# A change to a kernel

A Trainium2 kernel in raw Bass. Each change is traced through the code before it is run; then its result is given, and at the end why.

## The inputs

The reference program's inputs, by name, type and shape:

~~~text
x: float32 [12500, 256]
src: int32 [200000]
dst: int32 [200000]
L0_gnn_W: float32 [256, 512]
L0_gnn_b: float32 [256]
L0_ffn_router_w: float32 [8, 256]
L0_ffn_w1: float32 [8, 256, 256]
L0_ffn_b1: float32 [8, 256]
L0_ffn_w2: float32 [8, 256, 256]
L0_ffn_b2: float32 [8, 256]
~~~

## The kernel

This version passes the check below. Parts that the changes do not touch are left out, as marked.

~~~python
import concourse.bass as bass
from concourse import mybir
from concourse.alu_op_type import AluOpType as ALU
from contextlib import ExitStack
P = 128
N = 12500
D = 256
E = 8
EDGES = 200000
T = (N + P - 1) // P
TAIL = N - (T - 1) * P
NP = T * P
CH = 125
NCH = EDGES // CH
GC = 32
NG = NCH // GC
BITS = 7
EXP0 = 16
POW0 = 4 * 6
GA = 6
H1, H2 = 4, 25
TP = H1 * H2
assert TP >= T
KEY = 16384
B = 7
NB = T // B
XT = 256
RB = 14
R = 1 << RB
assert R >= NP + XT
NT = (2 * NP + E * (XT - 1)) // XT + 1
DUMMY = NT - 2 * NP // XT
ROWS = E * R + DUMMY * XT
SCALE = 64.0
EPS = 1e-5
class Count:
    def __init__(self, eng, sem):
        self.eng, self.sem, self.base, self.n = eng, sem, 0, 0
    def start(self, base):
        self.base, self.n = base, 0
    def done(self, instruction):
        instruction.then_inc(self.sem, 1)
        self.n += 1
    def settle(self):
        self.eng.wait_ge(self.sem, self.base + self.n)
def gnn_moe(nc, x, src_cols, edge_rows, wg, bg, rw, w1, b1, w2, b2, out):
    f32, f16, bf16, i32, u16, u8 = (mybir.dt.float32, mybir.dt.float16, mybir.dt.bfloat16, mybir.dt.int32, mybir.dt.uint16,
                               mybir.dt.uint8)
    ACT = mybir.ActivationFunctionType
    AX = mybir.AxisListType
    ds = bass.ds
    SIZE = {f32: 4, i32: 4, f16: 2, bf16: 2, u16: 2}
    agg_rows = nc.dram_tensor("agg_rows", [NP + P, D], f32).ap()
    tok_rows = nc.dram_tensor("tok_rows", [ROWS, 2 * D], f16).ap()
    y_rows = nc.dram_tensor("y_rows", [NT * XT, D], f32).ap()
    ctx = ExitStack()
    with ctx:
        def sb(name, shape, dt):
            return ctx.enter_context(nc.sbuf_tensor(name, shape, dt))
        def sem(name):
            return ctx.enter_context(nc.semaphore(name))
        xs = sb("xs", [P, T, D], f32)
# ... lines 63 to 65 left out
        rws = sb("rws", [P, 2, E], f32)
        b1s = sb("b1s", [P, E, 2], f32)
# ... lines 68 to 71 left out
        rstd = sb("rstd", [P, T], f32)
        nmr = sb("nmr", [P, T], f32)
# ... lines 74 to 83 left out
        comb = sb("comb", [P, 2, T], f32)
# ... lines 85 to 87 left out
        pow2 = sb("pow2", [P, NG], i32)
# ... lines 89 to 106 left out
        arena = sb("arena", [P, arena_bytes], u8)
        class Arena:
            def __init__(self):
                self.at = 0
            def take(self, shape, dt):
                n = SIZE[dt]
                for s in shape[1:]:
                    n *= s
                a = arena[0:shape[0], self.at:self.at + n].bitcast(dt)
                self.at += (n + 31) // 32 * 32
                assert self.at <= arena_bytes, self.at
                names = "abcd"[:len(shape) - 1]
                if len(names) > 1:
                    a = a.rearrange(f"p ({' '.join(names)}) -> p {' '.join(names)}",
                                    **{k: s for k, s in zip(names, shape[1:])})
                return a
# ... lines 123 to 136 left out
        vbuf = one.take([P, NG, T], u16)
# ... lines 138 to 160 left out
        t32 = three.take([P, B, D], f32)
# ... lines 162 to 181 left out
        which = four.take([P, 2 * T], i32)
# ... lines 183 to 187 left out
        bank = [ctx.enter_context(nc.psum_tensor(f"bank{i}", [P, 512], f32)) for i in range(8)]
        s_src, s_small, s_wg = sem("s_src"), sem("s_small"), sem("s_wg")
# ... lines 190 to 192 left out
        zeroed, iota_ready, consts_ready = sem("zeroed"), sem("iota_ready"), sem("consts_ready")
        pool_done, vec_done = sem("pool_done"), sem("vec_done")
        passed, turn = sem("passed"), sem("turn")
        std_ready, ln_ready, var_ready = sem("std_ready"), sem("ln_ready"), sem("var_ready")
        onehots_ready, onehots_used, last_ready, last_taken = (sem("onehots_ready"), sem("onehots_used"),
                                                               sem("last_ready"), sem("last_taken"))
# ... lines 199 to 204 left out
        cid_ready, scaled, x32_ready = sem("cid_ready"), sem("scaled"), sem("x32_ready")
# ... lines 206 to 209 left out
        pg_full = [sem("pg_full0"), sem("pg_full1")]
        pg_used = sem("pg_used")
# ... lines 212 to 226 left out
        out_ready, s_out = sem("out_ready"), sem("s_out")
        block = ctx.enter_context(nc.Block())
        x_chunk = T // len(s_x)
        def tokens(a, t, n):
            return a[ds(t * P, n * P), :].rearrange("(s p) d -> p s d", p=P)
        @block.sync
        def _(sp):
            sp.dma_start(srcs, src_cols).then_inc(s_src, 16)
            sp.dma_start(bgs[:, :], bg.rearrange("(a d) -> a d", a=1).broadcast_to([P, D])).then_inc(s_small, 16)
            sp.dma_start(wgf, wg).then_inc(s_wg, 16)
            for c in range(len(s_x)):
                n = x_chunk if c < len(s_x) - 1 else x_chunk - 1
                sp.dma_start(xs[:, c * x_chunk:c * x_chunk + n, :], tokens(x, c * x_chunk, n)).then_inc(s_x[c], 16)
            sp.wait_ge(zeroed, 1)
            sp.dma_start(xs[0:TAIL, T - 1, :], x[(T - 1) * P:N, :]).then_inc(s_x[-1], 16)
            sp.dma_start(rws[:, :, :].rearrange("p a e -> p (a e)"), rw).then_inc(s_small, 16)
            sp.dma_start(b1s[:, :, :].rearrange("p a e -> p (a e)"), b1).then_inc(s_small, 16)
            sp.wait_ge(s_small, 48)
            sp.dma_start(agg_rows[NP:NP + P, :], bgs[:, :]).then_inc(s_brow, 16)
            sp.wait_ge(zt_ready, 1)
            for j in range(DUMMY):
                sp.dma_start(tok_rows[E * R + j * XT:E * R + (j + 1) * XT, :].rearrange("(h p) d -> p h d", p=P),
                             zt[:, :, :]).then_inc(dummies_stored, 16)
            sp.wait_ge(brow_zeroed, 1)
            sp.wait_ge(bparts_ready, 1)
            for n in range(3):
                sp.dma_start(brow[n:n + 1, :], bpart[:, n, :]).then_inc(s_brows, 16)
            def load_weight(w, e, c):
                sp.dma_start(wst[:, c, :], w[ds(e, 1), c * P:(c + 1) * P, :].rearrange("e k f -> k (e f)")
                             ).then_inc(s_wst[c], 16)
            def store_agg(i):
                for k in range(2):
                    sp.wait_ge(agg_copied, 2 * i + k + 1)
                    sp.dma_start(agg_rows[ds((2 * i + k) * P, P), :], pb[:, k, :]).then_inc(agg_stored[k], 16)
            def store_and_load(i, c, w, e):
                store_agg(i)
                sp.wait_ge(w_prep, i + 1)
                load_weight(w, e, c)
# ... lines 265 to 281 left out
            for k in range(2):
                sp.wait_ge(scattered[k], 16 * 2 * B * (NB // 2))
            for e in range(E):
                row = sp.value_load(zrow[0:1, e:e + 1], min_val=0, max_val=E * R - XT)
# ... lines 286 to 289 left out
            def load_tile(j, k):
                row = sp.value_load(tab[0:1, 1, ds(j, 1)], min_val=0, max_val=ROWS - XT)
                sp.dma_start(xd[:, k, :, :],
                             tok_rows[ds(row, XT), :].rearrange("(h p) d -> p h d", p=P)).then_inc(xd_full[k], 16)
            def store_tile(j, k):
                sp.wait_ge(y_taken, j + 1)
                sp.dma_start(y_rows[ds(j * XT, XT), :].rearrange("(h p) d -> p h d", p=P),
                             yb[:, k, :, :]).then_inc(y_stored[k], 16)
# ... lines 298 to 312 left out
            with sp.Fori(0, NB - 1) as b:
                sp.wait_ge(out_ready, b + 1)
                sp.dma_start(tokens(out, b * B, B), xs[:, ds(b * B, B), :]).then_inc(s_out, 16)
            sp.wait_ge(out_ready, NB)
            sp.dma_start(tokens(out, (NB - 1) * B, B - 1), xs[:, (NB - 1) * B:T - 1, :]).then_inc(s_out, 16)
            sp.dma_start(out[(T - 1) * P:N, :], xs[0:TAIL, T - 1, :]).then_inc(s_out, 16)
            sp.wait_ge(s_out, 16 * (NB + 1))
        @block.gpsimd
        def _(pool):
            did = Count(pool, pool_done)
            gp = nc.gpsimd
            gp.iota(iota, [[1, P], [0, 2]], 0, 0, allow_small_or_imprecise_dtypes=True).then_inc(iota_ready, 1)
            gp.memset(brow, 0.0).then_inc(brow_zeroed, 1)
            for j in range(GC):
                gp.memset(weigh[:, j // 2, :, j % 2], 2.0 ** (BITS * j + EXP0 - 127)).then_inc(iota_ready, 1)
            gp.memset(zt[:, :, :], 0.0).then_inc(zt_ready, 1)
            gp.memset(onesh, 1.0).then_inc(consts_ready, 1)
            did.done(gp.iota(pow2[:, :].bitcast(f32), [[1, NG]], POW0 // 4, 0, allow_small_or_imprecise_dtypes=True))
            gp.memset(xs[:, T - 1, :], 0.0).then_inc(zeroed, 1)
            gp.memset(one8[:, :], 1.0).then_inc(consts_ready, 1)
            gp.memset(zcol[:, :], 0.0).then_inc(consts_ready, 1)
            gp.memset(eps[:, :], EPS).then_inc(iota_ready, 1)
            gp.iota(nid[:, :], [[P, T]], 0, 1, allow_small_or_imprecise_dtypes=True).then_inc(consts_ready, 1)
            did.done(gp.memset(ident[:, :], 0.0))
            did.done(gp.memset(identh[:, :], 0.0))
            did.settle()
            gp.tensor_scalar(pow2[:, :], pow2[:, :].bitcast(f32), float(4 << 23), None, ALU.mult).then_inc(consts_ready, 1)
            for m in (ident, identh):
                gp.affine_select(out=m[:, :], in_=m[:, :], compare_op=ALU.not_equal, fill=1.0, base=0,
                                 pattern=[[-1, P]], channel_multiplier=1).then_inc(consts_ready, 1)
            def prepare_weight(ws, e, m, c, base):
                did.start(base)
                pool.wait_ge(s_wst[c], 16 * m + 16)
                pool.sem_inc(turn, 1)
                did.done(gp.tensor_scalar(wst[:, c, :], wst[:, c, :], SCALE, None, ALU.mult))
                did.settle()
                high, low = (ws[:, n, ds(e, 1), c, :].rearrange("p e f -> p (e f)") for n in range(2))
                did.done(gp.tensor_copy(high, wst[:, c, :]))
                did.settle()
                gp.tensor_tensor(low, wst[:, c, :], high, ALU.subtract).then_inc(w_prep, 1)
            def low_tokens(i, first):
                for k in range(2):
                    pool.wait_ge(x32_ready, 2 * i + k + 1)
                    if not first:
                        pool.wait_ge(g_ready, 2 * i + k - 1)
                    gp.tensor_tensor(xl[:, k, :], x32[:, k, :], xh[:, k, :], ALU.subtract).then_inc(xl_ready, 1)
            def add_self(i):
                for k in range(2):
                    pool.wait_ge(self_copied, 2 * i + k + 1)
                    xt_ = xs[:, ds(2 * i + k, 1), :].rearrange("p a d -> p (a d)")
                    gp.tensor_tensor(xt_, xt_, sf[:, k, :], ALU.add).then_inc(self_added, 1)
            gp.iota(kcode, [[KEY, CH]], KEY, 0, allow_small_or_imprecise_dtypes=True).then_inc(consts3_ready, 1)
            did.done(gp.memset(tri, 1.0))
# ... lines 366 to 371 left out
            gp.affine_select(out=tri, in_=tri, compare_op=ALU.is_gt, fill=0.0, base=0,
                             pattern=[[1, P]], channel_multiplier=-1).then_inc(consts3_ready, 1)
            pool.wait_ge(s_small, 48)
            low_tokens(0, True)
            before_w = did.n
# ... lines 377 to 388 left out
            def gather_edges(b, k):
                pool.wait_ge(cid_ready, b + 2)
                pool.sem_inc(turn, 1)
                for s in range(B):
                    gp.indirect_dma_start(er[:, k, s, :], None, edge_rows,
                                          bass.IndirectOffsetOnAxis(cst[:, k, s:s + 1], 0)).then_inc(er_full[k], 16)
# ... lines 395 to 400 left out
            pool.wait_ge(s_brow, 16)
            def gather_agg(b, k):
                pool.wait_ge(pidx_ready, b + 1)
                pool.sem_inc(turn, 1)
                for s in range(B):
                    gp.indirect_dma_start(pg[:, k, s, :], None, agg_rows,
                                          bass.IndirectOffsetOnAxis(pidx[:, k, s:s + 1], 0)).then_inc(pg_full[k], 16)
            def scatter_tokens(b, k):
                pool.wait_ge(sidx_ready, b + 1)
                pool.sem_inc(turn, 1)
                for s in range(B):
                    for r in range(2):
                        gp.indirect_dma_start(tok_rows, bass.IndirectOffsetOnAxis(sidx[:, k, r, s:s + 1], 0),
                                              thl[:, k, s, :], None).then_inc(scattered[k], 16)
            gather_agg(0, 0)
            with pool.Fori(0, NB // 2 - 1) as i:
                gather_agg(2 * i + 1, 1)
                scatter_tokens(2 * i, 0)
                gather_agg(2 * i + 2, 0)
                scatter_tokens(2 * i + 1, 1)
            gather_agg(NB - 1, 1)
            scatter_tokens(NB - 2, 0)
            scatter_tokens(NB - 1, 1)
            pool.wait_ge(experts_done, 1)
            def gather_results(b, k):
                pool.wait_ge(yidx_ready, b + 1)
                pool.sem_inc(turn, 1)
                for s in range(B):
                    for r in range(2):
                        gp.indirect_dma_start(yg[:, k, r, s, :], None, y_rows,
                                              bass.IndirectOffsetOnAxis(yidx[:, k, r, s:s + 1], 0)
                                              ).then_inc(yg_full[k], 16)
            with pool.Fori(0, NB // 2) as i:
                for k in range(2):
                    gather_results(2 * i + k, k)
        @block.scalar
        def _(act):
            sc = nc.scalar
            act.wait_ge(var_ready, 1)
            act.wait_ge(iota_ready, 2 + GC)
            sc.activation(rstd[:, :], mv[:, :, 1], ACT.Sqrt, bias=eps[:, :]).then_inc(std_ready, 1)
            act.wait_ge(ln_ready, 1)
            act.wait_ge(s_brows, 48)
            def normalise(i):
                for k in range(2):
                    t = 2 * i + k
                    sc.activation(xn[:, k, :], xs[:, ds(t, 1), :].rearrange("p a d -> p (a d)"), ACT.Identity,
                                  bias=nmr[:, ds(t, 1)], scale=rstd[:, ds(t, 1)]).then_inc(xn_ready, 1)
            def take_transposed(i, first):
                for k in range(2):
                    act.wait_ge(xt_ready, 2 * i + k + 1)
                    sc.activation(xh[:, k, :], bank[k][:, 0:D], ACT.Copy).then_inc(xh_ready, 1)
                    if not first:
                        act.wait_ge(xl_ready, 2 * i + k - 1)
                    sc.activation(x32[:, k, :], bank[k][:, 0:D], ACT.Copy).then_inc(x32_ready, 1)
            def take_products(i, k, first):
                act.wait_ge(g_ready, 2 * i + k + 1)
                if not first:
                    act.wait_ge(agg_stored[k], 16 * i)
                sc.activation(pb[:, k, :], bank[5 + k][:, 0:D], ACT.Copy, scale=1.0 / SCALE).then_inc(agg_copied, 1)
                if not first:
                    act.wait_ge(self_added, 2 * i + k - 1)
                sc.activation(sf[:, k, :], bank[2 + k][:, 0:D], ACT.Copy, scale=1.0 / SCALE).then_inc(self_copied, 1)
            def scale_group(g):
                act.wait_ge(last_taken, g + 1)
                v = vbuf[:, ds(g, 1), :].rearrange("p a t -> p (a t)")
                sc.activation(v.bitcast(bf16), v, ACT.Copy, scale=pow2[:, ds(g, 1)].bitcast(f32)).then_inc(scaled, 1)
            def pair_step(i, first, ahead):
                take_products(i, 0, first)
                if ahead:
                    act.wait_ge(xt_ready, 2 * i + 4)
                    normalise(i + 2)
                take_products(i, 1, first)
                take_transposed(i + 1, False)
                scale_group(i)
            normalise(0)
            take_transposed(0, True)
            normalise(1)
            pair_step(0, True, True)
            with act.Fori(1, T // 2 - 2) as i:
                pair_step(i, False, True)
            pair_step(T // 2 - 2, False, False)
            take_products(T // 2 - 1, 0, False)
            take_products(T // 2 - 1, 1, False)
            for g in range(T // 2 - 1, NG):
                scale_group(g)
            def token_batch(b, k):
                act.wait_ge(var_ready, b + 2)
                sc.activation(rstd[:, ds(b * B, B)], mv[:, ds(b * B, B), 1], ACT.Sqrt,
                              bias=eps[:, :]).then_inc(std_ready, 1)
                act.wait_ge(ln_ready, b + 2)
                for s in range(B):
                    t = b * B + s
                    sc.activation(t32[:, s, :], xs[:, ds(t, 1), :].rearrange("p a d -> p (a d)"), ACT.Identity,
                                  bias=nmr[:, ds(t, 1)], scale=rstd[:, ds(t, 1)]).then_inc(t_ready, 1)
                for s in range(B):
                    act.wait_ge(tt_ready, b * B + s + 1)
                    sc.activation(tT[:, s % 2, :], bank[s % 2][:, 0:D], ACT.Copy).then_inc(ttc_ready, 1)
                act.wait_ge(ldiff_ready, b + 1)
                sc.activation(lex, lg, ACT.Exp).then_inc(lexp_ready, 1)
            with act.Fori(0, NB // 2) as i:
                for k in range(2):
                    token_batch(2 * i + k, k)
            act.wait_ge(tab_ready, 1)
            def take_tokens(j, k, first):
                act.wait_ge(xt4_ready, j + 1)
                if not first:
                    act.wait_ge(h_ready, j - 1)
                sc.activation(xT[:, k, 0, :, :].rearrange("p a b -> p (a b)"),
                              bank[k][:, :].bitcast(f16)[:, 0:2 * XT], ACT.Copy).then_inc(xt4_hi, 1)
            def hidden(j, k, first):
                e = act.value_load(tab[0:1, 0, ds(j, 1)], min_val=0, max_val=E - 1)
                act.wait_ge(h_ready, j + 1)
                if not first:
                    act.wait_ge(hl_ready, j - 1)
                for c in range(2):
                    last = sc.activation(h32[:, k, c, :], bank[2 + k][:, c * XT:(c + 1) * XT], ACT.Gelu,
                                         bias=b1s[:, ds(e, 1), c], scale=1.0 / SCALE)
                last.then_inc(gelu_ready, 1)
            def step_of_two(i, first):
                for k in range(2):
                    take_tokens(2 * i + k + 2, k, False)
                    hidden(2 * i + k + 1, 1 - k, first and k == 0)
# ... lines 524 to 531 left out
        def _(pe):
            mm = nc.tensor.matmul
            pe.wait_ge(consts_ready, 7)
            def group_of_chunks(g, k, first):
                pe.wait_ge(onehots_ready, g + 1)
                if not first:
                    pe.wait_ge(last_taken, g)
                for c in range(GC):
                    last = mm(bank[4][:, 0:TP], oh_lo[:, k, c // 2, :, c % 2], oh_hi[:, c // 2, :, c % 2],
                              start=(c == 0), stop=(c == GC - 1))
                last.then_inc(onehots_used, 1)
            def node_linear(i, k, first):
                pe.wait_ge(xh_ready, 2 * i + k + 1)
                pe.wait_ge(xl_ready, 2 * i + k + 1)
                if not first:
                    pe.wait_ge(self_copied, 2 * i + k - 1)
                    pe.wait_ge(agg_copied, 2 * i + k - 1)
                n = 0
                for c in range(2):
                    for a, w in ((xh, 0), (xh, 1), (xl, 0)):
                        for to, half in ((bank[2 + k], 0), (bank[5 + k], 1)):
                            mm(to[:, 0:D], a[:, k, c * P:(c + 1) * P], wgs[:, w, c, half * D:(half + 1) * D],
                               start=(n == 0), stop=(n == 5 and half == 0))
                        n += 1
                mm(bank[5 + k][:, 0:D], onesh, brow, start=False, stop=True).then_inc(g_ready, 1)
            def node_transposes(i, first):
                for k in range(2):
                    pe.wait_ge(xn_ready, 2 * i + k + 1)
                    if not first:
                        pe.wait_ge(x32_ready, 2 * i + k - 1)
                    for c in range(2):
                        last = nc.tensor.transpose(bank[k][:, c * P:(c + 1) * P], xn[:, k, c * P:(c + 1) * P],
                                                   ident[:, :])
                    last.then_inc(xt_ready, 1)
            def pair_step(i, first):
                node_transposes(i + 1, False)
                node_linear(i, 0, first)
                node_linear(i, 1, first)
# ... lines 570 to 572 left out
            node_transposes(0, True)
            pair_step(0, True)
            group_of_chunks(GA, 0, False)
            pair_step(1, False)
            group_of_chunks(GA + 1, 1, False)
            with pe.Fori(1, (NG - GA) // 2) as i:
                for u in range(2):
                    pair_step(2 * i + u, False)
                    group_of_chunks(2 * i + GA + u, u, False)
            with pe.Fori(NG - GA, T // 2 - 1) as i:
                pair_step(i, False)
            node_linear(T // 2 - 1, 0, False)
            node_linear(T // 2 - 1, 1, False)
            pe.wait_ge(consts3_ready, 7)
            def token_batch(b, k, first):
                for s in range(B + 1):
                    if s < B:
                        pe.wait_ge(t_ready, b * B + s + 1)
                        if not (first and s < 2):
                            pe.wait_ge(ttc_ready, b * B + s - 1)
                        for c in range(2):
                            last = nc.tensor.transpose(bank[s % 2][:, c * P:(c + 1) * P],
                                                       t32[:, s, c * P:(c + 1) * P], ident[:, :])
                        last.then_inc(tt_ready, 1)
                    if s >= 1:
                        q = s - 1
                        pe.wait_ge(ttc_ready, b * B + q + 1)
                        for c in range(2):
                            last = mm(bank[2][:, q * E:(q + 1) * E], tT[:, q % 2, c * P:(c + 1) * P], rws[:, c, :],
                                      start=(c == 0), stop=(c == 1))
                last.then_inc(lg_ready, 1)
                pe.wait_ge(msk_ready, b + 1)
                places = bank[3][:, 0:(B + 1) * E]
                mm(places, tri, msk.rearrange("p a e -> p (a e)"), start=True, stop=False)
                for s in range(B):
                    n = B - s
                    last = mm(bank[3][:, (s + 1) * E:(B + 1) * E].rearrange("p (a e) -> p a e", e=E), ones,
                              msk[:, s:s + 1, :].broadcast_to([P, n, E]), start=False, stop=(s == B - 1))
                last.then_inc(pos_ready, 1)
            token_batch(0, 0, True)
            token_batch(1, 1, False)
            with pe.Fori(1, NB // 2) as i:
                for k in range(2):
                    token_batch(2 * i + k, k, False)
            pe.wait_ge(tab_ready, 1)
            pe.wait_ge(w_prep, 4 * E)
            def tile_in(i, k, j, first):
                pe.wait_ge(xd_full[k], 16 * i + 16)
                if not first:
                    pe.wait_ge(xt4_hi, j - 1)
                    pe.wait_ge(xt4_lo, j - 1)
                for w in range(2):
                    flip = bank[k + 6 * w][:, :].bitcast(f16)
                    for c in range(2):
                        for h in range(2):
                            at = c * XT + h * P
                            last = nc.tensor.transpose(flip[:, at:at + P],
                                                       xd[:, k, h, w * D + c * P:w * D + (c + 1) * P], identh[:, :])
                last.then_inc(xt4_ready, 1)
            def expert_of(j):
                return pe.value_load(tab[0:1, 0, ds(j, 1)], min_val=0, max_val=E - 1)
# ... lines 634 to 661 left out
            def step_of_two(i, first):
                e = [expert_of(2 * i), expert_of(2 * i + 1), expert_of(2 * i + 2)]
                for k in range(2):
                    j = 2 * i + k
                    tile_in(i + 1, k, j + 2, False)
                    tile_hidden(j + 1, 1 - k, e[k + 1], first and k == 0)
                    tile_out(j, k, e[k], first)
# ... lines 669 to 679 left out
        def _(dve):
            ve = nc.vector
            did = Count(dve, vec_done)
            def step(instruction):
                did.done(instruction)
                did.settle()
# ... lines 686 to 692 left out
            did.done(ve.scalar_tensor_tensor(hi2, part, -float(H2), srcs, ALU.mult, ALU.add))
            dve.wait_ge(s_small, 48)
            step(ve.tensor_scalar(brest, bgs[0:1, :], SCALE, None, ALU.mult))
            for n in range(3):
# ... lines 697 to 708 left out
            def layer_statistics(b):
                for s in range(B):
                    did.done(ve.bn_stats(bst3[:, s, :], xs[:, ds(b * B + s, 1), :].rearrange("p a d -> p (a d)")))
                did.settle()
                dve.sem_inc(passed, 1)
                for s in range(B):
                    did.done(ve.bn_aggr(mvb[:, s, :], bst3[:, s, :]))
                did.settle()
                did.done(ve.tensor_copy(mv[:, ds(b * B, B), :], mvb[:, :, :]))
            dve.wait_ge(iota_ready, 2 + GC)
            dve.wait_ge(consts_ready, 7)
            def pairs(table, g):
                return table[:, ds(g * GC, GC)].rearrange("p (c q) -> p c q", q=2).unsqueeze(2)
            def low_onehots(g, k, first):
                if not first:
                    dve.wait_ge(onehots_used, g - 1)
                ve.tensor_tensor(oh_lo[:, k, :, :, :], iota[0:CH, :, :].unsqueeze(1).broadcast_to([CH, GC // 2, P, 2]),
                                 pairs(lo7, g).broadcast_to([CH, GC // 2, P, 2]), ALU.is_equal)
# ... lines 727 to 742 left out
            def take_group(g):
                dve.wait_ge(onehots_used, g + 1)
                sums = bank[4][:, 0:T].bitcast(u16).rearrange("p (t h) -> p t h", h=2)
                ve.tensor_scalar(vbuf[:, ds(g, 1), :].rearrange("p a t -> p (a t)"), sums[:, :, 1], 7, None,
                                  ALU.logical_shift_right).then_inc(last_taken, 1)
            def group(g, k, first, base):
                did.start(base)
                low_onehots(g, k, isinstance(g, int) and g < 2)
                if not first:
                    take_group(g - 1)
                high_onehots(g, first)
            per = 2 * B + 1
            for c in range(len(s_x)):
                if c < GA:
                    group(c, c % 2, c == 0, before)
                    before += 3
                dve.wait_ge(s_x[c], 16 if c < len(s_x) - 1 else 32)
                for k in range(2):
                    did.start(before)
                    layer_statistics(2 * c + k)
                    before += per
            did.settle()
            dve.sem_inc(var_ready, 1)
            dve.wait_ge(std_ready, 1)
            did.done(ve.reciprocal(rstd[:, :], rstd[:, :]))
            did.settle()
            ve.scalar_tensor_tensor(nmr[:, :], mv[:, :, 0], -1.0, rstd[:, :], ALU.mult, ALU.mult).then_inc(ln_ready, 1)
            before += 1
            with dve.Fori(GA // 2, NG // 2) as i:
                for k in range(2):
                    group(2 * i + k, k, False, before + 3 * (2 * i + k - GA))
            did.start(before + 3 * (NG - GA))
            take_group(NG - 1)
            dve.wait_ge(scaled, NG)
            step(ve.tensor_reduce(rstd[:, :], vbuf.bitcast(bf16).rearrange("p g t -> p t g"), AX.X, ALU.max))
            group_of, field = gat, slots[:, 0, :]
            bits = rstd[:, :].bitcast(i32)
            step(ve.tensor_scalar(group_of[:, :], bits, 25, None, ALU.logical_shift_right))
            step(ve.tensor_scalar(group_of[:, :], group_of[:, :], float((POW0 + 4) // 4), 0.0, ALU.subtract, ALU.max))
            step(ve.tensor_scalar(bits, bits, 0x01FF0000, 128 << 23, ALU.bitwise_and, ALU.bitwise_or))
            step(ve.tensor_scalar(nmr[:, :], rstd[:, :], 8.0, float(EXP0), ALU.mult, ALU.subtract))
            step(ve.tensor_scalar(field, nmr[:, :], 293.0, None, ALU.mult))
            step(ve.tensor_scalar(field, field, 11, None, ALU.logical_shift_right))
            step(ve.scalar_tensor_tensor(cid[:, :], group_of[:, :], float(GC), field, ALU.mult, ALU.add))
            dve.sem_inc(cid_ready, 1)
            before2 = did.base + did.n
            PER2 = 9
            def give_chunks(b, k):
                ve.tensor_copy(cst[:, k, :], cid[:, ds(b * B, B)]).then_inc(cid_ready, 1)
            def edge_batch(b, k, i, ahead):
                dve.wait_ge(er_full[k], 16 * B * i + 16 * B)
                did.done(ve.tensor_tensor(ekey, er[:, k, :, CH:2 * CH],
                                          kcode.unsqueeze(1).broadcast_to([P, B, CH]), ALU.add))
                did.done(ve.tensor_tensor(eeq, er[:, k, :, 0:CH],
                                          nid[:, ds(b * B, B)].unsqueeze(2).broadcast_to([P, B, CH]), ALU.is_equal))
                did.settle()
                if ahead:
                    give_chunks(b + 2, k)
                step(ve.tensor_tensor(eeq, eeq, ekey, ALU.mult))
# ... lines 802 to 810 left out
            give_chunks(1, 1)
            with dve.Fori(0, NB // 2 - 1) as i:
                for k in range(2):
                    did.start(before2 + (2 * i + k) * (PER2 - 1))
                    edge_batch(2 * i + k, k, i, True)
            for k in range(2):
                did.start(before2 + (NB - 2 + k) * (PER2 - 1))
                edge_batch(NB - 2 + k, k, NB // 2 - 1, False)
            assert did.n == PER2 - 1
            before3 = did.base + did.n
            dve.sem_inc(gat_ready, 1)
            dve.wait_ge(consts3_ready, 7)
            dve.wait_ge(self_added, 2 * (T // 2))
            def give_rows(b, k):
                did.done(ve.tensor_copy(pidx[:, k, :], gat[:, ds(b * B, B)]))
                did.settle()
                dve.sem_inc(pidx_ready, 1)
            def token_batch(b, k, i, first, ahead):
                def bc(a):
                    return a.unsqueeze(2).broadcast_to([P, B, E])
                if ahead:
                    give_rows(b + 1, 1 - k)
                else:
                    did.n += 1
                dve.wait_ge(pg_full[k], 16 * B * i + 16 * B)
                xb = xs[:, ds(b * B, B), :]
                step(ve.tensor_tensor(xb, xb, pg[:, k, :, :], ALU.add))
                dve.sem_inc(passed, 1)
                layer_statistics(b)
                did.settle()
                dve.sem_inc(var_ready, 1)
                dve.wait_ge(std_ready, b + 2)
                rb, nb = rstd[:, ds(b * B, B)], nmr[:, ds(b * B, B)]
                step(ve.reciprocal(rb, rb))
                ve.scalar_tensor_tensor(nb, mv[:, ds(b * B, B), 0], -1.0, rb, ALU.mult, ALU.mult).then_inc(ln_ready, 1)
                dve.wait_ge(t_ready, b * B + B)
                if not first:
                    dve.wait_ge(scattered[k], 16 * 2 * B * i)
                hi, lo = thl[:, k, :, 0:D], thl[:, k, :, D:2 * D]
                step(ve.tensor_copy(hi, t32))
                step(ve.tensor_tensor(lo, t32, hi, ALU.subtract))
                step(ve.tensor_tensor(xb, xb, t32, ALU.add))
                dve.wait_ge(lg_ready, b + 1)
                m, q, d, c1, c2 = (r7[:, n, :] for n in range(5))
                logit = bank[2][:, 0:B * E].rearrange("p (a e) -> p a e", e=E)
                step(ve.tensor_reduce(m, logit, AX.X, ALU.max))
                did.done(ve.tensor_tensor(lg, logit, bc(m), ALU.subtract))
                did.settle()
                dve.sem_inc(ldiff_ready, 1)
                dve.wait_ge(lexp_ready, b + 1)
                step(ve.tensor_reduce(q, lex, AX.X, ALU.add))
                step(ve.reciprocal(q, q))
                step(ve.tensor_tensor(pr, lex, bc(q), ALU.mult))
                rk = rank.unsqueeze(1).broadcast_to([P, B, E])
                def pick(top, hot):
                    step(ve.tensor_reduce(top, pr, AX.X, ALU.max))
                    step(ve.tensor_tensor(tmp, pr, bc(top), ALU.is_equal))
                    step(ve.tensor_tensor(tmp, tmp, rk, ALU.mult))
                    step(ve.tensor_reduce(q, tmp, AX.X, ALU.max))
                    step(ve.tensor_tensor(hot, rk, bc(q), ALU.is_equal))
                pick(c1, oh1)
                step(ve.scalar_tensor_tensor(pr, oh1, -2.0, pr, ALU.mult, ALU.add))
                pick(c2, oh2)
                step(ve.tensor_tensor(d, c1, c2, ALU.add))
                step(ve.tensor_scalar(d, d, 1e-12, None, ALU.max))
                step(ve.reciprocal(d, d))
                did.done(ve.tensor_tensor(comb[:, 0, ds(b * B, B)], c1, d, ALU.mult))
                did.done(ve.tensor_tensor(comb[:, 1, ds(b * B, B)], c2, d, ALU.mult))
                did.done(ve.tensor_tensor(msk[:, 0:B, :], oh1, oh2, ALU.add))
                did.settle()
                dve.sem_inc(msk_ready, 1)
                dve.wait_ge(pos_ready, b + 1)
                place = bank[3][:, 0:B * E].rearrange("p (a e) -> p a e", e=E)
                step(ve.tensor_tensor(pos, place, base8[:, :].unsqueeze(1).broadcast_to([P, B, E]), ALU.add))
                for r, hot in ((0, oh1), (1, oh2)):
                    step(ve.tensor_tensor(tmp, hot, pos, ALU.mult))
                    step(ve.tensor_reduce(c1 if r == 0 else c2, tmp, AX.X, ALU.add))
                for r, v in ((0, c1), (1, c2)):
                    did.done(ve.tensor_copy(sidx[:, k, r, :], v))
                    did.done(ve.tensor_copy(slots[:, r, ds(b * B, B)], v))
                did.done(ve.tensor_tensor(base8[:, :], base8[:, :], bank[3][:, B * E:(B + 1) * E], ALU.add))
                did.settle()
                dve.sem_inc(sidx_ready, 1)
            step(ve.tensor_copy(base8[:, :], eoff))
            give_rows(0, 0)
            start3 = before3 + 2
            did.start(start3)
            token_batch(0, 0, 0, True, True)
            PER3 = did.n
            did.start(start3 + PER3)
            token_batch(1, 1, 0, True, True)
            with dve.Fori(1, NB // 2 - 1) as i:
                for k in range(2):
                    did.start(start3 + (2 * i + k) * PER3)
                    token_batch(2 * i + k, k, i, False, True)
            did.start(start3 + (NB - 2) * PER3)
            token_batch(NB - 2, 0, NB // 2 - 1, False, True)
            did.start(start3 + (NB - 1) * PER3 - 1)
            token_batch(NB - 1, 1, NB // 2 - 1, False, False)
            step(ve.tensor_copy(zrow[:, :], base8[:, :]))
            dve.sem_inc(zrow_ready, 1)
            step(ve.tensor_tensor(cnt[:, :], base8[:, :], eoff, ALU.subtract))
            step(ve.tensor_scalar(nt8, cnt[:, :], float(XT - 1), None, ALU.add))
            step(ve.tensor_scalar(nt8, nt8, 8, None, ALU.logical_shift_right))
            step(ve.tensor_copy(ntf, nt8))
            step(ve.tensor_tensor_scan(cend, ntf, zero8, 0.0, ALU.add, ALU.add))
            step(ve.tensor_copy(cnt[:, :], cend))
            step(ve.tensor_copy(base8[:, :], ntf))
            step(ve.tensor_tensor_scan(jidx, one8[:, :].broadcast_to([P, NT]), zcol[:, :].broadcast_to([P, NT]), -1.0, ALU.add,
                                       ALU.add))
            step(ve.tensor_tensor(tge, cnt[:, :].unsqueeze(1).broadcast_to([P, NT, E]),
                                  jidx.unsqueeze(2).broadcast_to([P, NT, E]), ALU.is_le))
            step(ve.tensor_reduce(tej, tge, AX.X, ALU.add))
            step(ve.tensor_tensor(tge, tge, base8[:, :].unsqueeze(1).broadcast_to([P, NT, E]), ALU.mult))
            step(ve.tensor_reduce(tst, tge, AX.X, ALU.add))
            step(ve.tensor_tensor(tst, jidx, tst, ALU.subtract))
            step(ve.tensor_scalar(tst, tst, float(XT), None, ALU.mult))
# ... lines 928 to 942 left out
            def take_tokens(j, k, first):
                dve.wait_ge(xt4_ready, j + 1)
                if not first:
                    dve.wait_ge(h_ready, j - 1)
                ve.tensor_copy(xT[:, k, 1, :, :].rearrange("p a b -> p (a b)"),
                               bank[6 + k][:, :].bitcast(f16)[:, 0:2 * XT]).then_inc(xt4_lo, 1)
            def split_hidden(j, k, first):
                dve.wait_ge(gelu_ready, j + 1)
                if not first:
                    dve.wait_ge(y_ready, j - 1)
                ve.tensor_copy(hh[:, k, :, :], h32[:, k, :, :]).then_inc(hh_ready, 1)
                dve.wait_ge(hh_ready, j + 1)
                ve.tensor_tensor(hl[:, k, :, :], h32[:, k, :, :], hh[:, k, :, :], ALU.subtract).then_inc(hl_ready, 1)
            def take_results(i, j, k, first):
                e = dve.value_load(tab[0:1, 0, ds(j, 1)], min_val=0, max_val=E - 1)
                dve.wait_ge(y_ready, j + 1)
                if not first:
                    dve.wait_ge(y_stored[k], 16 * i)
                bias = b2s[:, ds(e, 1), :].broadcast_to([P, 2, D])
                ve.scalar_tensor_tensor(yb[:, k, :, :], bank[4 + k][:, :].rearrange("p (h d) -> p h d", h=2),
                                        1.0 / SCALE, bias, ALU.mult, ALU.add).then_inc(y_taken, 1)
            def step_of_two(i, first):
                for k in range(2):
                    j = 2 * i + k
                    take_tokens(j + 2, k, False)
                    split_hidden(j + 1, 1 - k, first and k == 0)
                    take_results(i, j, k, first)
# ... lines 970 to 978 left out
            take_results(NT // 2 - 1, NT - 1, 1, False)
            def give_slots(b, k, base):
                did.start(base)
                did.done(ve.tensor_copy(yidx[:, k, :, :], slots[:, :, ds(b * B, B)]))
                did.settle()
                dve.sem_inc(yidx_ready, 1)
            def result_batch(b, k, i, ahead, base):
                did.start(base)
                dve.wait_ge(yg_full[k], 16 * 2 * B * i + 16 * 2 * B)
# ... lines 988 to 1005 left out
def kernel(x, src, dst, L0_gnn_W, L0_gnn_b, L0_ffn_router_w, L0_ffn_w1, L0_ffn_b1, L0_ffn_w2, L0_ffn_b2):
# ... lines 1007 to 1026 left out
    args = [nc.dram_tensor(k, v.shape, mb.dt.from_np(v.dtype), kind="ExternalInput").ap() for k, v in arrays.items()]
    out = nc.dram_tensor("out", (N, D), mb.dt.float32, kind="ExternalOutput").ap()
# ... lines 1029 to 1031 left out
~~~

## The check

Each version is built for the chip and then run in the instruction-level simulator with its race detector on. The run must end, and the outputs must be finite and agree with the reference within bounds. A version can fail by a data race, a semaphore race, a deadlock, NaN or inf, wrong values, a read of memory that it has not written, or a refusal by the build. The simulator fills memory that was never written with NaN and refuses most reads of bytes that still belong to an earlier tile. The race detector takes semaphore waits and drains, with what follows from them, as order. Queue order serves between TensorE's matmuls and transposes, except in the row-tile case below; on another engine it does not order a compute instruction's write after an earlier compute instruction's read, whatever the distance. It also counts as data races, when nothing orders them, two engines on one PSUM bank and 32-partition quadrant, reads included; two matmuls from different row tiles of one tiling mode into one bank and quadrant; and two Pool instructions in which different Q7 cores both read or both write the same 16 partitions, the cores being counted from each operand's start partition. A wait on an engine's compute instruction covers its earlier compute instructions. Most reads of SBUF or PSUM bytes last written under another tensor's name are refused, padding included.

## Change 1, to the kernel above

~~~diff
--- before.py
+++ after.py
@@ -233,14 +233,14 @@
         def _(sp):
             sp.dma_start(srcs, src_cols).then_inc(s_src, 16)
             sp.dma_start(bgs[:, :], bg.rearrange("(a d) -> a d", a=1).broadcast_to([P, D])).then_inc(s_small, 16)
+            sp.dma_start(rws[:, :, :].rearrange("p a e -> p (a e)"), rw).then_inc(s_small, 16)
+            sp.dma_start(b1s[:, :, :].rearrange("p a e -> p (a e)"), b1).then_inc(s_small, 16)
             sp.dma_start(wgf, wg).then_inc(s_wg, 16)
             for c in range(len(s_x)):
                 n = x_chunk if c < len(s_x) - 1 else x_chunk - 1
                 sp.dma_start(xs[:, c * x_chunk:c * x_chunk + n, :], tokens(x, c * x_chunk, n)).then_inc(s_x[c], 16)
             sp.wait_ge(zeroed, 1)
             sp.dma_start(xs[0:TAIL, T - 1, :], x[(T - 1) * P:N, :]).then_inc(s_x[-1], 16)
-            sp.dma_start(rws[:, :, :].rearrange("p a e -> p (a e)"), rw).then_inc(s_small, 16)
-            sp.dma_start(b1s[:, :, :].rearrange("p a e -> p (a e)"), b1).then_inc(s_small, 16)
             sp.wait_ge(s_small, 48)
             sp.dma_start(agg_rows[NP:NP + P, :], bgs[:, :]).then_inc(s_brow, 16)
             sp.wait_ge(zt_ready, 1)
@@ -413,14 +413,13 @@
                         gp.indirect_dma_start(tok_rows, bass.IndirectOffsetOnAxis(sidx[:, k, r, s:s + 1], 0),
                                               thl[:, k, s, :], None).then_inc(scattered[k], 16)
             gather_agg(0, 0)
+            gather_agg(1, 1)
             with pool.Fori(0, NB // 2 - 1) as i:
-                gather_agg(2 * i + 1, 1)
-                scatter_tokens(2 * i, 0)
-                gather_agg(2 * i + 2, 0)
-                scatter_tokens(2 * i + 1, 1)
-            gather_agg(NB - 1, 1)
-            scatter_tokens(NB - 2, 0)
-            scatter_tokens(NB - 1, 1)
+                for k in range(2):
+                    gather_agg(2 * i + k + 2, k)
+                    scatter_tokens(2 * i + k, k)
+            for k in range(2):
+                scatter_tokens(NB - 2 + k, k)
             pool.wait_ge(experts_done, 1)
             def gather_results(b, k):
                 pool.wait_ge(yidx_ready, b + 1)
@@ -436,6 +435,15 @@
         @block.scalar
         def _(act):
             sc = nc.scalar
+            def scale_group(g):
+                act.wait_ge(last_taken, g + 1)
+                v = vbuf[:, ds(g, 1), :].rearrange("p a t -> p (a t)")
+                sc.activation(v.bitcast(bf16), v, ACT.Copy, scale=pow2[:, ds(g, 1)].bitcast(f32)).then_inc(scaled, 1)
+            SA = GA - 2
+            act.wait_ge(iota_ready, 2 + GC)
+            act.wait_ge(consts_ready, 7)
+            for g in range(SA):
+                scale_group(g)
             act.wait_ge(var_ready, 1)
             act.wait_ge(iota_ready, 2 + GC)
             sc.activation(rstd[:, :], mv[:, :, 1], ACT.Sqrt, bias=eps[:, :]).then_inc(std_ready, 1)
@@ -461,33 +469,30 @@
                 if not first:
                     act.wait_ge(self_added, 2 * i + k - 1)
                 sc.activation(sf[:, k, :], bank[2 + k][:, 0:D], ACT.Copy, scale=1.0 / SCALE).then_inc(self_copied, 1)
-            def scale_group(g):
-                act.wait_ge(last_taken, g + 1)
-                v = vbuf[:, ds(g, 1), :].rearrange("p a t -> p (a t)")
-                sc.activation(v.bitcast(bf16), v, ACT.Copy, scale=pow2[:, ds(g, 1)].bitcast(f32)).then_inc(scaled, 1)
-            def pair_step(i, first, ahead):
+            def pair_step(i, first, ahead, group):
                 take_products(i, 0, first)
                 if ahead:
                     act.wait_ge(xt_ready, 2 * i + 4)
                     normalise(i + 2)
                 take_products(i, 1, first)
                 take_transposed(i + 1, False)
-                scale_group(i)
+                if group:
+                    scale_group(i + SA)
             normalise(0)
             take_transposed(0, True)
             normalise(1)
-            pair_step(0, True, True)
-            with act.Fori(1, T // 2 - 2) as i:
-                pair_step(i, False, True)
-            pair_step(T // 2 - 2, False, False)
+            pair_step(0, True, True, True)
+            with act.Fori(1, NG - SA) as i:
+                pair_step(i, False, True, True)
+            for i in range(NG - SA, T // 2 - 1):
+                pair_step(i, False, i < T // 2 - 2, False)
             take_products(T // 2 - 1, 0, False)
             take_products(T // 2 - 1, 1, False)
-            for g in range(T // 2 - 1, NG):
-                scale_group(g)
-            def token_batch(b, k):
+            def deviations(b):
                 act.wait_ge(var_ready, b + 2)
                 sc.activation(rstd[:, ds(b * B, B)], mv[:, ds(b * B, B), 1], ACT.Sqrt,
                               bias=eps[:, :]).then_inc(std_ready, 1)
+            def tokens_of(b):
                 act.wait_ge(ln_ready, b + 2)
                 for s in range(B):
                     t = b * B + s
@@ -496,11 +501,16 @@
                 for s in range(B):
                     act.wait_ge(tt_ready, b * B + s + 1)
                     sc.activation(tT[:, s % 2, :], bank[s % 2][:, 0:D], ACT.Copy).then_inc(ttc_ready, 1)
+            def exponentials(b):
                 act.wait_ge(ldiff_ready, b + 1)
                 sc.activation(lex, lg, ACT.Exp).then_inc(lexp_ready, 1)
-            with act.Fori(0, NB // 2) as i:
-                for k in range(2):
-                    token_batch(2 * i + k, k)
+            deviations(0)
+            tokens_of(0)
+            with act.Fori(0, NB - 1) as b:
+                deviations(b + 1)
+                exponentials(b)
+                tokens_of(b + 1)
+            exponentials(NB - 1)
             act.wait_ge(tab_ready, 1)
             def take_tokens(j, k, first):
                 act.wait_ge(xt4_ready, j + 1)
@@ -584,7 +594,7 @@
             node_linear(T // 2 - 1, 0, False)
             node_linear(T // 2 - 1, 1, False)
             pe.wait_ge(consts3_ready, 7)
-            def token_batch(b, k, first):
+            def logits(b, first):
                 for s in range(B + 1):
                     if s < B:
                         pe.wait_ge(t_ready, b * B + s + 1)
@@ -601,6 +611,7 @@
                             last = mm(bank[2][:, q * E:(q + 1) * E], tT[:, q % 2, c * P:(c + 1) * P], rws[:, c, :],
                                       start=(c == 0), stop=(c == 1))
                 last.then_inc(lg_ready, 1)
+            def places_of(b):
                 pe.wait_ge(msk_ready, b + 1)
                 places = bank[3][:, 0:(B + 1) * E]
                 mm(places, tri, msk.rearrange("p a e -> p (a e)"), start=True, stop=False)
@@ -609,11 +620,11 @@
                     last = mm(bank[3][:, (s + 1) * E:(B + 1) * E].rearrange("p (a e) -> p a e", e=E), ones,
                               msk[:, s:s + 1, :].broadcast_to([P, n, E]), start=False, stop=(s == B - 1))
                 last.then_inc(pos_ready, 1)
-            token_batch(0, 0, True)
-            token_batch(1, 1, False)
-            with pe.Fori(1, NB // 2) as i:
-                for k in range(2):
-                    token_batch(2 * i + k, k, False)
+            logits(0, True)
+            with pe.Fori(0, NB - 1) as b:
+                places_of(b)
+                logits(b + 1, False)
+            places_of(NB - 1)
             pe.wait_ge(tab_ready, 1)
             pe.wait_ge(w_prep, 4 * E)
             def tile_in(i, k, j, first):
@@ -774,14 +785,15 @@
             did.start(before + 3 * (NG - GA))
             take_group(NG - 1)
             dve.wait_ge(scaled, NG)
-            step(ve.tensor_reduce(rstd[:, :], vbuf.bitcast(bf16).rearrange("p g t -> p t g"), AX.X, ALU.max))
+            latest, chunk = comb[:, 0, :], comb[:, 1, :]
+            step(ve.tensor_reduce(latest, vbuf.bitcast(bf16).rearrange("p g t -> p t g"), AX.X, ALU.max))
             group_of, field = gat, slots[:, 0, :]
-            bits = rstd[:, :].bitcast(i32)
+            bits = latest.bitcast(i32)
             step(ve.tensor_scalar(group_of[:, :], bits, 25, None, ALU.logical_shift_right))
             step(ve.tensor_scalar(group_of[:, :], group_of[:, :], float((POW0 + 4) // 4), 0.0, ALU.subtract, ALU.max))
             step(ve.tensor_scalar(bits, bits, 0x01FF0000, 128 << 23, ALU.bitwise_and, ALU.bitwise_or))
-            step(ve.tensor_scalar(nmr[:, :], rstd[:, :], 8.0, float(EXP0), ALU.mult, ALU.subtract))
-            step(ve.tensor_scalar(field, nmr[:, :], 293.0, None, ALU.mult))
+            step(ve.tensor_scalar(chunk, latest, 8.0, float(EXP0), ALU.mult, ALU.subtract))
+            step(ve.tensor_scalar(field, chunk, 293.0, None, ALU.mult))
             step(ve.tensor_scalar(field, field, 11, None, ALU.logical_shift_right))
             step(ve.scalar_tensor_tensor(cid[:, :], group_of[:, :], float(GC), field, ALU.mult, ALU.add))
             dve.sem_inc(cid_ready, 1)
@@ -825,31 +837,38 @@
                 did.done(ve.tensor_copy(pidx[:, k, :], gat[:, ds(b * B, B)]))
                 did.settle()
                 dve.sem_inc(pidx_ready, 1)
-            def token_batch(b, k, i, first, ahead):
-                def bc(a):
-                    return a.unsqueeze(2).broadcast_to([P, B, E])
-                if ahead:
-                    give_rows(b + 1, 1 - k)
-                else:
-                    did.n += 1
-                dve.wait_ge(pg_full[k], 16 * B * i + 16 * B)
+            def new_features(b, k, half, ahead):
+                dve.wait_ge(pg_full[k], 16 * B * half + 16 * B)
                 xb = xs[:, ds(b * B, B), :]
                 step(ve.tensor_tensor(xb, xb, pg[:, k, :, :], ALU.add))
-                dve.sem_inc(passed, 1)
+                if ahead:
+                    give_rows(b + 2, k)
+                else:
+                    dve.sem_inc(passed, 1)
                 layer_statistics(b)
                 did.settle()
                 dve.sem_inc(var_ready, 1)
+            def normaliser(b):
                 dve.wait_ge(std_ready, b + 2)
                 rb, nb = rstd[:, ds(b * B, B)], nmr[:, ds(b * B, B)]
                 step(ve.reciprocal(rb, rb))
                 ve.scalar_tensor_tensor(nb, mv[:, ds(b * B, B), 0], -1.0, rb, ALU.mult, ALU.mult).then_inc(ln_ready, 1)
+            def split_tokens(b, k, i, first):
                 dve.wait_ge(t_ready, b * B + B)
                 if not first:
                     dve.wait_ge(scattered[k], 16 * 2 * B * i)
+                xb = xs[:, ds(b * B, B), :]
                 hi, lo = thl[:, k, :, 0:D], thl[:, k, :, D:2 * D]
-                step(ve.tensor_copy(hi, t32))
+                did.done(ve.tensor_copy(hi, t32))
+                did.done(ve.tensor_tensor(xb, xb, t32, ALU.add))
+                did.settle()
                 step(ve.tensor_tensor(lo, t32, hi, ALU.subtract))
-                step(ve.tensor_tensor(xb, xb, t32, ALU.add))
+            def token_batch(b, k, i, first, more, ahead):
+                def bc(a):
+                    return a.unsqueeze(2).broadcast_to([P, B, E])
+                split_tokens(b, k, i, first)
+                if more:
+                    new_features(b + 1, 1 - k, i + k, ahead)
                 dve.wait_ge(lg_ready, b + 1)
                 m, q, d, c1, c2 = (r7[:, n, :] for n in range(5))
                 logit = bank[2][:, 0:B * E].rearrange("p (a e) -> p a e", e=E)
@@ -857,6 +876,8 @@
                 did.done(ve.tensor_tensor(lg, logit, bc(m), ALU.subtract))
                 did.settle()
                 dve.sem_inc(ldiff_ready, 1)
+                if more:
+                    normaliser(b + 1)
                 dve.wait_ge(lexp_ready, b + 1)
                 step(ve.tensor_reduce(q, lex, AX.X, ALU.add))
                 step(ve.reciprocal(q, q))
@@ -893,20 +914,24 @@
                 dve.sem_inc(sidx_ready, 1)
             step(ve.tensor_copy(base8[:, :], eoff))
             give_rows(0, 0)
-            start3 = before3 + 2
+            give_rows(1, 1)
+            new_features(0, 0, 0, True)
+            normaliser(0)
+            start3 = did.base + did.n
             did.start(start3)
-            token_batch(0, 0, 0, True, True)
+            token_batch(0, 0, 0, True, True, True)
             PER3 = did.n
             did.start(start3 + PER3)
-            token_batch(1, 1, 0, True, True)
-            with dve.Fori(1, NB // 2 - 1) as i:
+            token_batch(1, 1, 0, True, True, True)
+            with dve.Fori(1, NB // 2 - 2) as i:
                 for k in range(2):
                     did.start(start3 + (2 * i + k) * PER3)
-                    token_batch(2 * i + k, k, i, False, True)
-            did.start(start3 + (NB - 2) * PER3)
-            token_batch(NB - 2, 0, NB // 2 - 1, False, True)
-            did.start(start3 + (NB - 1) * PER3 - 1)
-            token_batch(NB - 1, 1, NB // 2 - 1, False, False)
+                    token_batch(2 * i + k, k, i, False, True, True)
+            did.start(start3 + (NB - 4) * PER3)
+            token_batch(NB - 4, 0, NB // 2 - 2, False, True, True)
+            token_batch(NB - 3, 1, NB // 2 - 2, False, True, False)
+            token_batch(NB - 2, 0, NB // 2 - 1, False, True, False)
+            token_batch(NB - 1, 1, NB // 2 - 1, False, False, False)
             step(ve.tensor_copy(zrow[:, :], base8[:, :]))
             dve.sem_inc(zrow_ready, 1)
             step(ve.tensor_tensor(cnt[:, :], base8[:, :], eoff, ALU.subtract))
~~~

### Trace

1. The hunks, in order.
 - SP: the `rws` and `b1s` loads move up; `s_small` still collects three increments of 16.
 - Pool: new order of `gather_agg` and `scatter_tokens` (`pg`, `pidx`, `sidx`, `thl`, `pg_full`, `scattered`).
 - ACT: `scale_group` moves up, with SA = 4; `pair_step` gains `group`; `token_batch` splits into `deviations`, `tokens_of`, `exponentials`.
 - PE: `token_batch` splits into `logits` (banks 0, 1, 2) and `places_of` (bank 3).
 - DVE: `latest` and `chunk` use `comb` instead of `rstd` and `nmr`; the token batches become a pipeline with new counter bases.

2. SP. All printed waits on `s_small` ask for 48, the full total of three DMAs, so the order of the three does not matter. The Trainium skill's DMA page says only the full count shows landed data; 48 is that count. Closed.

3. Sizes: T = 98, NB = 14, NG = 50, T//2 = 49.
 The early ACT loop takes g = 0..3 and waits for `last_taken` 1..4. `take_group(g-1)` runs inside `group(g)`, and groups 0..5 run in the statistics loop, which gives `last_taken` 5 without anything from ACT.
 The printed PE `group_of_chunks` waits only on DVE. Where PE calls groups 0..5 is in left-out lines.
 `pow2` has its last write under `consts_ready`; the seven increments are `onesh`, `one8`, `zcol`, `nid`, `pow2`, `ident`, `identh`, so the wait for 7 covers it.

4. Can ACT now block on a group that PE reaches only after more ACT work?
 `pair_step(i)` scales group i+4, which needs `onehots_used` i+5. PE issues group g after its own `pair_step(g-6)`, so group i+4 follows PE `pair_step(i-2)`, whose inputs ACT gave earlier.
 At i = 0, group 4 was taken early. At i = 1, group 5 is taken in DVE's `group(6)`, whose `low_onehots` needs only `onehots_used` 5.
 At i = 45, group 49 follows PE `pair_step(43)`, the last trip of `Fori(1, 22)`.
 The count of `scaled` is 4 + 1 + 45 = 50, as `dve.wait_ge(scaled, NG)` asks. Then i = 46 normalises 48, and i = 47 has `ahead` false. No cycle.

5. The wait for `scaled` 50 now passes while ACT may still run pair steps 46 and 47, which read `rstd` and `nmr`. Would DVE overwrite them?
 The reduce now writes `comb[:, 0, :]` and the field step writes `comb[:, 1, :]`. Both are f32 [P, T] slices written before they are read, each followed by a settle, and `bitcast(i32)` keeps the element size. The final `comb` values come later on DVE after settles.
 The next writes of `rstd` and `nmr` come in the token phase, after `dve.wait_ge(self_added, 98)`. `self_added` 98 needs `self_copied` 98, which is later on ACT than every `normalise`. That also orders ACT's own write in `deviations(0)` after its old reads, through `var_ready` 2.

6. Row indices. `give_rows(0)` and `give_rows(1)` open; `new_features(b)` gives b+2 after its settled read of `pg[:, k]`.
 Pool order is g0, g1, g2, s0, g3, s1, ..., g13, s11, s12, s13.
 g2 needs `pidx_ready` 3, from `new_features(0)`. g3 needs 4, from `new_features(1)` inside `token_batch(0)`.
 The last `ahead` call is `new_features(11)` in `token_batch(10)`, giving row batch 13; the total is 14.
 `pidx[:, k]` is rewritten only after `pg_full[k]` shows the earlier gathers finished, and `pg[:, k]` only after its add settled.
 The `half` argument: b = 2i+k makes b+1 carry half i for k = 0 and i+1 for k = 1, so batch 2 waits for `pg_full[0]` 224. No gather of batch b+2 can count early, because its indices come after the wait for b.

7. Does a pool gather ahead of a scatter stall DVE? `split_tokens(2)` waits for `scattered[0]` 224, from s0. Before s0 stands g2, released by `new_features(0)`; s0 needs `sidx_ready` 1, the end of `token_batch(0)`. Generally s(b-2) stands behind g(b), released by `new_features(b-2)`. It moves. The same wait protects `thl[:, k]` and, later in the batch, `sidx[:, k]`.

8. ACT, PE and DVE together for batch b.
 DVE: `split_tokens(b)`, `new_features(b+1)` (`var_ready` b+3), wait `lg_ready` b+1, `ldiff_ready`, `normaliser(b+1)` (wait `std_ready` b+3), wait `lexp_ready`, `msk_ready`, wait `pos_ready`.
 ACT: `deviations(b+1)`, `exponentials(b)`, `tokens_of(b+1)`. PE: `places_of(b)`, `logits(b+1)`.
 `tokens_of(b+1)` waits for transposes behind `places_of(b)`, which need `msk_ready`; that needs `lexp_ready`, issued by ACT already. At b = 0, `new_features(0)` and `normaliser(0)` serve `deviations(0)` and `tokens_of(0)`. At b = 13, `more` is false and PE and ACT end with `places_of(13)` and `exponentials(13)`. No loop of waits.

9. Buffers under overlap.
 - `t32`: ACT rewrites it after `ln_ready` b+3, which follows the settled copies and add in `split_tokens(b)`; PE's reads are covered by ACT's waits on all seven `tt_ready` values.
 - bank 2: `logits(b+1)` comes after `msk_ready` b+1, hence after DVE's settled logit reads.
 - bank 3: `places_of(b+1)` follows `msk_ready` b+2, after the settle that ends batch b.
 - banks 0 and 1: PE's q = 6 wait covers the last copy of the earlier batch.
 - `lg`, `lex`, `msk`: guarded by `lexp_ready`, the settled reads before the next `ldiff_ready`, and `pos_ready`.
 - `rstd`, `nmr`, `mv`: batches b and b+1 use disjoint columns; `bst3` and `mvb` are settled between uses.
 The PSUM page of the Trainium skill lets two engines conflict only on one bank and quadrant; no such pair is left unordered.

10. In `split_tokens`, the copy to `hi` and the add into `xb` now run without a settle between. They share only reads of `t32`; `lo` reads `hi` after the settle. ACT's reads of that `xs` batch are covered by `t_ready`.

11. Counter bases. `start3 = did.base + did.n` includes the preliminaries. `PER3` comes from `token_batch(0)`; `first` alters waits only, so batches 1..9 have equal counts. `Fori(1, 5)` covers batches 2..9. Batch 10 restarts at 10·`PER3`, and batches 11..13 run on the same count, so the missing `give_rows` and the absent last features need no correction. How the later phase forms its base is in left-out lines.

12. The riskiest new access is ACT's rewrite of `t32` for b+1 while DVE is inside batch b; `act.wait_ge(ln_ready, b + 2)`, met only after `split_tokens` has settled, closes it. The early release of `scaled` is matched by the move to `comb`. No printed line yields a fault; the forecast is a pass, with the unseen counter base as the remaining doubt.

Verdict before the run: it passes the check (chance of passing: 85 in 100).

### Result

The version passed the check.

## Why change 1 passed

A near version failed with a data race:

~~~text
RaceCondition: Single-core race (core 0)
WRITE(arena) without proper synchronization with prior op READ(arena) which is DVE instruction #817, but this WRITE is only synchronized with DVE instructions through #816. The current op is SDMA packets on SWDGE queue 0 (qPoolDynamic) engines 0,1,2,3,4,5,6,7,8,9,10,11,12,13,14,15 (#112 on engine 0).
Prior Instruction I-4156 : DVE TensorTensor out=[dt.float32@xs_set:[[25088, 128], [1, 1792]]] in=[dt.float32@xs_set:[[25088, 128], [1, 1792]], dt.float32@arena_set:[[15000, 128], [1, 1792]]] op=AluOpType.add  update:S[vec_done]++1
[cut]
~~~

From that version to this one:

~~~diff
--- before.py
+++ after.py
@@ -840,9 +840,10 @@
             def new_features(b, k, half, ahead):
                 dve.wait_ge(pg_full[k], 16 * B * half + 16 * B)
+                xb = xs[:, ds(b * B, B), :]
+                step(ve.tensor_tensor(xb, xb, pg[:, k, :, :], ALU.add))
                 if ahead:
                     give_rows(b + 2, k)
-                xb = xs[:, ds(b * B, B), :]
-                step(ve.tensor_tensor(xb, xb, pg[:, k, :, :], ALU.add))
-                dve.sem_inc(pg_used, 1)
+                else:
+                    dve.sem_inc(passed, 1)
                 layer_statistics(b)
                 did.settle()
~~~

The easiest place to break it is the reuse of `pg[:, k]`. `gather_agg(b + 2, k)` refills that half, and its printed code waits only for `pool.wait_ge(pidx_ready, b + 1)`, with its own batch number as `b`. So `pidx_ready` has to mean both that the indices are ready and that DVE has finished with the old rows.

In this version `step(ve.tensor_tensor(xb, xb, pg[:, k, :, :], ALU.add))` settles first. Only then does `give_rows(b + 2, k)` copy the indices, settle and raise `pidx_ready`.

The near version called `give_rows` before that add. The message fits: the read is DVE instruction #817, I-4156, an add from `arena_set` into `xs_set` with 1792 = 7 × 256 floats per partition. The SWDGE write into `arena` was ordered only through #816, likely the `pidx` copy. The part of the message shown does not name the writing instruction; it is likely the gather of the batch two ahead. The near version raised `pg_used` after the add, but the printed `gather_agg` does not wait on it.

The starting kernel called `give_rows(b + 1, 1 - k)` at the head of batch b, when the other half's add had already settled in batch b - 1.

The rule, that a DMA write issued by Pool needs a wait covering DVE's earlier read, comes from the check and the message.

On a chip. No chip run of this version is shown, and a pass in the simulator leaves that open.

The trace in hindsight. Step 6 decided it: "`pg[:, k]` only after its add settled" is the order that the near version lacked.

Step 5 has a false detail: "the field step writes `comb[:, 1, :]`". That slice is `chunk`, written by `ve.tensor_scalar(chunk, latest, 8.0, float(EXP0), ...)`; the field step reads it and writes `slots[:, 0, :]`. The conclusion stands, since each of these is a `step`. Step 5 also says that pair steps 46 and 47 read `rstd` and `nmr`; only 46 does, through `normalise(48)`, because at 47 `ahead` is false, as step 4 notes. The need to leave `rstd` and `nmr` alone is unchanged.

Step 12 put the rewrite of `t32` first, where the near version failed at `pg`.

Steps 3 and 11 rested partly on left-out lines: PE's groups 0 to 5 and the later counter base. The pass settles both for the simulator. The other counts hold on recounting, among them 50 for `scaled`, 14 row batches and 224.

To carry over. When a software pipeline lets a gather run further ahead, check that the semaphore releasing the gather is raised after the settled last read of the buffer half it refills, not merely after its indices are written.
